# A change to a kernel

A Trainium2 kernel in raw Bass. Each change is traced through the code before it is run; then its result is given, and at the end why.

## The inputs

The reference program's inputs, by name, type and shape:

~~~text
x: float32 [2, 2048, 512]
cond_1024: float32 [2, 512]
L0_cond_Wx: float32 [512, 512]
L0_cond_Wh: float32 [512, 512]
L0_cond_b: float32 [512]
L0_ffn_w1: float32 [2048, 512]
L0_ffn_b1: float32 [2048]
L0_ffn_w2: float32 [512, 2048]
L0_ffn_b2: float32 [512]
~~~

## The kernel

This version passes the check below. Parts that the changes do not touch are left out, as marked.

~~~python
from contextlib import ExitStack
import concourse.bass as bass
from concourse import mybir
ALU = mybir.AluOpType
ACT = mybir.ActivationFunctionType
F32 = mybir.dt.float32
BF16 = mybir.dt.bfloat16
F16 = mybir.dt.float16
U16 = mybir.dt.uint16
I16 = mybir.dt.int16
I32 = mybir.dt.int32
AX_X = mybir.AxisListType.X
AX_XY = mybir.AxisListType.XY
AX_XYZ = mybir.AxisListType.XYZ
P = 128
BATCH, T, D, F = 2, 2048, 512, 2048
KT = D // P
FT = F // P
COLS = P
CHUNKS = COLS // BATCH
STEPS = T // CHUNKS
# ... lines 22 to 24 left out
assert FIXED % 4 == 0 and STEPS % 2 == 0
# ... lines 26 to 29 left out
GTOK = 512
NTOK = BATCH * T
GROUPS = NTOK // GTOK
SLOTS_PER_GROUP = GTOK // COLS
FIRST_GROUP = (STEPS - GUESS) // SLOTS_PER_GROUP
assert FIRST_GROUP * SLOTS_PER_GROUP == STEPS - GUESS == FIXED
X_ORDER = tuple((i + FIRST_GROUP) % GROUPS for i in range(GROUPS))
HALF = GTOK // 2
# ... lines 38 to 42 left out
    step = STEPS - GUESS + (n - GUESS_FROM) // 2
    return step if n >= GUESS_FROM and (n - GUESS_FROM) % 2 == 0 and step < STEPS else None
KEPT, SPILL = 4, 3
LAST = 4
HELD = (8, 9, 10, 11)
PLACE = {0: 0, 1: 1, 2: 2, 3: 3, 5: 0, 6: 1, 7: 2}
SPILLED = (5, 6, 7)
TURNS = (1, 5, 6, 7, 3, 0, 2, LAST)
TOKENS = (5, 3, 6, 4, 7, 0, 1, 2)
def tokens(g):
    return TOKENS[g]
STORED_AT = {1: 1, 5: 0, 6: 3, 7: 0, 3: 3, 0: 0, 2: 2}
Q_SLOT = {6: 5, 7: 4, 3: 0, 0: 1, 2: 2, LAST: 6}
AHEAD = 2
assert GROUPS == KEPT + SPILL + 1
QUARTERS = 4
PAIRS = FT // 2
# ... lines 60 to 69 stand in the diff
ROW_BANK, COUNT_BANK = 7, 7
BESIDE_FIX = {4: (0, 3), 5: (3, 6), 6: (6, 9), 7: (9, 12), 8: (12, 15), 9: (15, 18),
              10: (18, 20), 11: (20, 23), 12: (23, 26)}
def holder_of(i):
    before = [e for e in range(i) if FIRST_BANK[e] == FIRST_BANK[i]]
    return before[-1] if before else None
def first_tile(i):
    return (i + 2) % FT
ACC_RING = 4
LATE = HELD[0]
SCALED_PAIRS = (GROUPS - 1) * PAIRS + LATE // 2
EPS = 1e-8
ROUND = 1.5 * 2.0 ** 23
ACT_MAX = 255.0
W_MIN, W_MAX = -128.0, 127.0
LOWEST = -1.0e30
BITS_UNIT = 2.0 ** -24
HQ_RING = 8
OWN = (0, 4, 8, 12)
Y_RING = KT
# ... lines 90 to 95 left out
def rnn_ffn_program(nc, xT, h0T, wx, wh, bT, w1, b1T, w2, b2T, ident, yT):
    with ExitStack() as ctx:
# ... lines 98 to 101 left out
        arena_words = (STEPS * KT * COLS + (1 + STEPS) * D + FT * GTOK
                       + HQ_RING * GTOK // 2 + GTOK)
        arena = sb("arena", [P, arena_words], F32)
        def part(at, words, dtype=F32):
            area = arena[:, at:at + words]
            return area if dtype == F32 else area.bitcast(dtype)
        xw_words = STEPS * KT * COLS
        xw_area = part(0, xw_words)
        xw = xw_area.rearrange("p (s k c) -> p s k c", s=STEPS, k=KT)
        q_words = GROUPS * KT * GTOK // 2
        q_ints = part(0, q_words, U16).rearrange("p (g k t) -> p g k t", g=GROUPS, k=KT)
        q = part(0, q_words, F16).rearrange("p (g k t) -> p g k t", g=GROUPS, k=KT)
        states_flat = part(xw_words, (1 + STEPS) * D)
# ... lines 115 to 118 left out
        fixed_flat = part(work, fixed_words)
        fixed = fixed_flat.rearrange("p (s k c) -> p s k c", k=KT, c=COLS)
        wx_sb = part(work, 2048).rearrange("p (k n) -> p k n", k=KT)
        w_in = part(work + 2048, 4096).rearrange("p (a n) -> p a n", a=2)
        assert fixed_words == 2048 + 4096
        after_fixed = work + fixed_words
        wh_sb = part(after_fixed, 2048).rearrange("p (k n) -> p k n", k=KT)
        wh_high = part(after_fixed + 2048, 1024, F16).rearrange("p (k n) -> p k n", k=KT)
        guess = part(after_fixed + 3072, 512, F16).rearrange("p (a k c) -> p a k c", a=2, k=KT)
        error = guess
        idle_in = part(after_fixed + 3584, GTOK // 2, BF16)
        seam_diff = part(after_fixed + 3584, 512).rearrange("p (k c) -> p k c", k=KT)
        error_first = part(after_fixed + 3584, GTOK // 2, F16).rearrange("p (k c) -> p k c", k=KT)
        def error_of(t):
            return error_first if t == 0 else error[:, t % 2]
        keep_words = FT * GTOK
        keep_at = xw_words + D - keep_words
        assert keep_at + KEPT * keep_words == work + keep_words
        keep_flat = part(keep_at, KEPT * keep_words)
        keep = keep_flat.rearrange("p (g f t) -> p g f t", g=KEPT, f=FT)
        rings = work + keep_words
        hidden = part(rings, HQ_RING * GTOK // 2, U16).rearrange("p (r t) -> p r t", r=HQ_RING)
        hq = part(rings, HQ_RING * GTOK // 2, F16).rearrange("p (r t) -> p r t", r=HQ_RING)
        q_second_ints = part(rings, KT * GTOK // 2, U16).rearrange("p (k t) -> p k t", k=KT)
        q_second = part(rings, KT * GTOK // 2, F16).rearrange("p (k t) -> p k t", k=KT)
        first_at = xw_words + D
        assert first_at == keep_at + STORED_AT[TURNS[0]] * keep_words
        q_first_ints = part(first_at, KT * GTOK // 2, U16).rearrange("p (k t) -> p k t", k=KT)
        q_first = part(first_at, KT * GTOK // 2, F16).rearrange("p (k t) -> p k t", k=KT)
        u_own = part(rings + HQ_RING * GTOK // 2, GTOK, I16).rearrange(
            "p (r t) -> p r t", r=2)
        last_tiles = FT - len(HELD)
        last_keep = part(0, last_tiles * GTOK).rearrange("p (f t) -> p f t", f=last_tiles)
        xb_pair = [part(at, KT * GTOK).rearrange("p (k t) -> p k t", k=KT)
                   for at in (last_tiles * GTOK, 0)]
        def xb(n):
            return xb_pair[n % 2]
        quarter_words = keep_words // QUARTERS
# ... lines 157 to 176 stand in the diff
        w1_words = sb("w1_words", [P, KT * F // 2], F32)
        w1t = w1_words[:, :].bitcast(F16).rearrange("p (k f) -> p k f", k=KT)
        wx_sums = w1_words[:, 0:4 * 2 * HALF].rearrange("p (i k n) -> p i k n", i=4, k=2)
        w2t = sb("w2t", [P, FT, D], F16)
        w1_ints = w2t
        x_done = x_in[:, X_ORDER[2]:X_ORDER[2] + 2]
        assert X_ORDER[3] == X_ORDER[2] + 1
        w2_ints = x_done.bitcast(F16).rearrange("p g k t -> p (g k t)").rearrange(
            "p (i f) -> p i f", i=KT)
        w2_words = HALF_F * HALF // 2
        assert 4 * w2_words == KT * F // 2
        def w2_part(c, r):
            return w2t[:, c * HALF_F:(c + 1) * HALF_F, r * HALF:(r + 1) * HALF]
        def w2_sum(m):
            area = w1_words[:, m * w2_words:(m + 1) * w2_words].bitcast(F16)
            return area.rearrange("p (f n) -> p f n", f=HALF_F)
        def last_at(f):
# ... lines 194 to 196 left out
        spill = nc.dram_tensor("spill", (SPILL, P, keep_words), F32, kind="Internal").ap()
# ... lines 198 to 307 left out
        spilled = [sem(f"spilled{n}") for n in range(QUARTERS)]
        fetched = [sem(f"fetched{n}") for n in range(QUARTERS)]
# ... lines 310 to 316 left out
        relu_ready = sem("relu_ready")
        own_rounded = sem("own_rounded")
        own_ready = sem("own_ready")
        whole_made = sem("whole_made")
        whole_sums = sem("whole_sums")
        w2_sums = sem("w2_sums")
        quarter_made = sem("quarter_made")
        quarter_taken = sem("quarter_taken")
# ... lines 325 to 327 left out
        y_ready = sem("y_ready")
# ... lines 329 to 332 left out
        xT_v = xT.rearrange("(k p) (g t) -> g p k t", p=P, t=GTOK)
        yT_v = yT.rearrange("(k p) (g t) -> g k p t", p=P, t=GTOK)
        xTk_v = xT.rearrange("(k p) (g t) -> g k p t", p=P, t=GTOK)
# ... lines 336 to 346 left out
        def wx_part(c, r):
            return wx_sb[:, 2 * c:2 * c + 2, r * HALF:(r + 1) * HALF]
        def x_part(i, c, t):
            return x_in[:, X_ORDER[i], 2 * c:2 * c + 2, t * HALF:(t + 1) * HALF]
        def x_sum(i, n):
            if n == 3:
                return x_part(i, 0, 1)
            if i < GROUPS - 2:
                free = xw_area[:, X_ORDER[GROUPS - 2 + i % 2] * KT * GTOK:][:, 0:KT * GTOK]
            else:
                free = x_in[:, X_ORDER[i - (GROUPS - 2)]].rearrange("p k t -> p (k t)")
            at = (1, 2, 4).index(n) * 2 * HALF
            return free[:, at:at + 2 * HALF].rearrange("p (k t) -> p k t", k=2)
# ... lines 360 to 364 left out
        def _(sp):
# ... lines 366 to 370 left out
            def load_x(i, par, first=False):
                if not first:
                    sp.wait_ge(x_landed[par], (i - 2) * 8 if par == 0 else (i - 1) * 8)
                nc.sync.dma_start(x_in[:, X_ORDER[i]], xT_v[X_ORDER[i]]).then_inc(x_landed[par], 16)
            def load_w(g, par, piece):
                sp.wait_ge(w_in_free, g + 1)
# ... lines 377 to 394 left out
            sp.wait_ge(product[3], GROUPS - 1)
            sp.wait_ge(w_in_free, 2 + KT)
# ... lines 397 to 399 left out
            sp.wait_ge(w1_turned, 16 * FT)
            sp.wait_ge(w_in_free, 2 + 2 * KT)
            for i in range(KT):
                nc.sync.dma_start_transpose(w2t[:, :, i * P:(i + 1) * P],
                                            w2_ints[:, i, :]).then_inc(w2_turned, 16)
            piece = keep_words // QUARTERS
            per = PAIRS // QUARTERS
            for s, g in enumerate(SPILLED):
                for n in range(QUARTERS):
                    sp.wait_ge(acc_kept, ACC_RING + TURNS.index(g) * PAIRS + (n + 1) * per)
                    if s > 0:
                        sp.wait_ge(spilled[n], 16 * s)
                    at = STORED_AT[g] * keep_words + n * piece
                    nc.sync.dma_start(spill[s, :, n * piece:(n + 1) * piece],
                                      keep_flat[:, at:at + piece]).then_inc(spilled[n], 16)
            def fetch(k):
                s, n = k // QUARTERS, k % QUARTERS
                if k < 2:
                    sp.wait_ge(relu_ready, PAIRS - len(OWN))
                    sp.wait_ge(own_ready, len(OWN))
# ... lines 420 to 427 stand in the diff
                nc.sync.dma_start(part(places[k], quarter_words),
                                  spill[s, :, n * piece:(n + 1) * piece]).then_inc(fetched[n], 16)
            def store(n):
                for d in range(KT):
                    sp.wait_ge(y_ready, Y_RING + n * KT + d + 1)
                    nc.sync.dma_start(yT_v[tokens(ORDER[n]), d], xb(n)[:, d]).then_inc(y_stored[d], 16)
            def load_again(n):
                for d in range(KT):
                    if n > 1:
                        sp.wait_ge(y_stored[d], (n - 1) * 16)
                    nc.sync.dma_start(xb(n)[:, d], xTk_v[tokens(ORDER[n]), d]).then_inc(xb_landed[n % 2][d], 16)
            sp.wait_ge(acc_ready, GROUPS * PAIRS)
            load_again(0)
            sp.wait_ge(relu_ready, 1)
            sp.wait_ge(own_ready, 1)
            load_again(1)
# ... lines 444 to 453 left out
            for d in range(KT):
                sp.wait_ge(y_stored[d], 16 * GROUPS)
        @block.gpsimd
        def _(pool):
# ... lines 458 to 462 left out
            def x_sums(i):
# ... lines 464 to 466 left out
                elif i > 2:
# ... lines 468 to 470 left out
                done = 4 * (i - 1)
                nc.gpsimd.tensor_tensor(x_sum(i, 1), x_part(i, 0, 1), x_part(i, 0, 0),
                                        ALU.subtract).then_inc(x_sums_ready, 1)
                pool.wait_ge(x_sums_ready, done + 1)
# ... lines 475 to 478 left out
                pool.wait_ge(x_sums_ready, done + 3)
# ... lines 480 to 490 left out
        def _(pe):
            pe.sem_inc(acc_kept, ACC_RING)
            pe.sem_inc(hq_used, HQ_RING)
            pe.sem_inc(y_ready, Y_RING)
            pe.sem_inc(y_half, 1)
            def idle_products(n, at, weights, source):
                for _ in range(n):
                    nc.tensor.matmul(bank[:, at, :], weights, source, start=True, stop=True)
            pe.wait_ge(idle_set, 1)
            idle_products(IDLE_START, 7, idle_in[:, 0:P], idle_in)
            def half_product(n, at, weights, x_half, first=False):
                for k in range(2):
                    for j in range(2):
                        mm = nc.tensor.matmul(bank[:, at, j * HALF:(j + 1) * HALF],
                                              weights[:, k, j * P:(j + 1) * P], x_half[:, k, :],
# ... lines 506 to 512 left out
                    elif k == 0 and guess_of(n) is not None:
# ... lines 514 to 545 left out
            def main_pass(first):
                with pe.Fori(0, STEPS // 2) as half:
                    s = half * 2
# ... lines 549 to 665 left out
            def keep_going(n, at=IDLE_BANK):
                idle_products(n, at, w2t[:, 0, 0:P], w2t[:, 0, 0:GTOK])
# ... lines 668 to 674 left out
            def unchecked_product(n, made):
                i, k = n // KT, n % KT
                mm = first_product(first_tile(i), k, q_first, FIRST_BANK[i])
                if i % 2 == 1 and k == KT - 1:
                    mm.then_inc(made, 1)
# ... lines 680 to 708 left out
            def first_pair(states_in, pair, made, last=False):
# ... lines 710 to 714 left out
                mm.then_inc(made, 1)
            def first_products(turn, states_in, last=False):
                for pair in range(PAIRS):
                    pe.wait_ge(acc_kept, turn * PAIRS + pair + 1)
# ... lines 719 to 727 left out
            def repair(r):
                pe.wait_ge(acc_kept, ACC_RING + PAIRS)
# ... lines 730 to 736 left out
            def first_again():
# ... lines 738 to 745 left out
                pe.wait_ge(kept_again, PAIRS)
# ... lines 747 to 750 left out
            for pair in range(SECOND_UNCHECKED, PAIRS):
# ... lines 752 to 755 left out
                else:
                    pe.wait_ge(acc_kept, PAIRS + pair + 1)
# ... lines 758 to 766 left out
            all_kept = ACC_RING + GROUPS * PAIRS - len(HELD) // 2
# ... lines 768 to 775 left out
            nc.tensor.matmul(bank[:, HIDDEN_BANK, P:P + 1], ones[:, :], stat_row[:, 0:1], start=True,
                             stop=True).then_inc(hid_spread, 1)
            keep_going(IDLE_HIDDEN[2], SPARE_BANK)
            pe.wait_ge(acc_kept, all_kept)
            pe.wait_ge(scales1_ready, 1)
            def second_product(g, f, d):
                return nc.tensor.matmul(bank[:, 4 + d, :], w2t[:, f, d * P:(d + 1) * P],
                                        hq[:, f % HQ_RING, :], start=(f == 0), stop=(f == FT - 1))
            def wait_hidden(g, f):
                first = f - f % 2
                mine = sum(o < first for o in OWN)
                if first in OWN:
                    pe.wait_ge(own_ready, g * len(OWN) + mine + 1)
                else:
                    pe.wait_ge(relu_ready, g * (PAIRS - len(OWN)) + first // 2 - mine + 1)
            def opening_products(g):
                for f in range(2):
# ... lines 793 to 799 stand in the diff
                for f in range(2):
                    second_product(g, f, KT - 1).then_inc(hq_used, 1)
            def last_products(g):
                for d in range(KT):
                    for f in range(FT - TOGETHER, FT):
                        if d == 0:
                            wait_hidden(g, f)
                        mm = second_product(g, f, d)
                        if d == KT - 1:
                            mm.then_inc(hq_used, 1)
                    if d < KT - 1:
                        mm.then_inc(y_acc, 1)
            def second_products(g):
                opening_products(g)
                for f in range(2, FT - TOGETHER):
                    wait_hidden(g, f)
                    for d in range(KT):
                        mm = second_product(g, f, d)
                    mm.then_inc(hq_used, 1)
                last_products(g)
            def quarter_product(at, weights, hidden_quarter, first=False):
# ... lines 821 to 850 stand in the diff
                else:
                    second_products(PLAIN.index(n))
        @block.scalar
        def _(act):
            x0_v = xTk_v[X_ORDER[0]]
            for k in range(KT):
                nc.scalar.dma_start(x_in[:, X_ORDER[0], k, :], x0_v[k]).then_inc(x0_in[k], 16)
            act.wait_ge(small_in, 32)
            def keep_direct(j):
                act.wait_ge(xw_acc, j + 1)
                first = X_ORDER[0] * SLOTS_PER_GROUP
                nc.scalar.activation(xw[:, first:first + SLOTS_PER_GROUP, j, :],
                                     bank[:, j, :].rearrange("p (s c) -> p s c", c=COLS),
                                     ACT.Identity, bias=b_sb[:, j:j + 1]).then_inc(xw_kept, 1)
            def keep_half(i, r, t, kept):
                out = xw_part(i, r, t)
                for j in range(2):
                    nc.scalar.activation(
                        out[:, :, j, :], bank[:, chain_bank(i), j * HALF:(j + 1) * HALF].rearrange(
# ... lines 870 to 961 left out
            def early_steps(first):
                with act.Fori(0, FIXED // 2) as half:
                    s = half * 2
# ... lines 965 to 985 left out
            def keep_tile(out, f, at, cols=slice(0, GTOK)):
                return nc.scalar.activation(out[:, cols], bank[:, at, cols], ACT.Identity,
                                            bias=bq1[:, f:f + 1], scale=s1_bits[:, f:f + 1])
            def keep_first(i, cols=slice(0, GTOK)):
                f = first_tile(i)
                return keep_tile(keep[:, STORED_AT[TURNS[0]], f, :], f, FIRST_BANK[i], cols)
            early_steps(0)
            covered = X_ORDER[2] * SLOTS_PER_GROUP
            with act.Fori(FIXED // 2, covered // 2) as half:
                for par in range(2):
                    late_step(0, half * 2 + par, par)
            act.wait_ge(w2_turned, 16 * KT)
            with act.Fori(covered // 2, STEPS // 2 - 1) as half:
                for par in range(2):
                    late_step(0, half * 2 + par, par)
# ... lines 1001 to 1012 left out
            for t in range(1, FIXED + 1):
# ... lines 1014 to 1016 left out
                if t == 7:
                    act.wait_ge(sums_scale_ready, 1)
                    act.wait_ge(acc_ready, 1)
                    keep_first(0, slice(0, HALF))
                elif t == 8:
                    keep_first(0, slice(HALF, GTOK)).then_inc(first_kept, 1)
                elif t == 9:
                    keep_first(1, slice(0, HALF))
                elif t == 10:
                    keep_first(1, slice(HALF, GTOK)).then_inc(acc_kept, 1)
                elif t == 11:
# ... lines 1028 to 1030 left out
            first_pairs_kept(2, PAIRS)
            act.wait_ge(flag_ready, 1)
            def repair(r):
                early_steps(r * STEPS)
                with act.Fori(FIXED // 2, STEPS // 2) as half:
                    for par in range(2):
                        late_step(r * STEPS, half * 2 + par, par)
                act.wait_ge(flag_ready, r + 1)
                act.sem_inc(flag_seen, 1)
            def kept_once_more():
                act.wait_ge(scales_again, 1)
                for pair in range(PAIRS):
# ... lines 1043 to 1045 left out
                act.wait_ge(made_again, PAIRS + SECOND_UNCHECKED)
# ... lines 1047 to 1053 left out
            for turn, g in enumerate(TURNS[:-1]):
# ... lines 1055 to 1057 left out
                staged = [s for s, h in enumerate(SPILLED)
                          if STORED_AT[h] == at and TURNS.index(h) < turn]
# ... lines 1060 to 1063 left out
                for pair in range(PAIRS):
                    act.wait_ge(acc_ready, turn * PAIRS + pair + 1)
                    if turn >= 2:
                        act.wait_ge(kept_seen, (turn - 2) * PAIRS + pair + 1)
                    if staged and pair % (PAIRS // QUARTERS) == 0:
                        act.wait_ge(spilled[pair * QUARTERS // PAIRS], (staged[-1] + 1) * 16)
                    f = 2 * pair
                    keep_pair(keep[:, at, f:f + 2, :], f)
            for pair in range(PAIRS):
                f = 2 * pair
                if f not in HELD:
                    act.wait_ge(acc_ready, (GROUPS - 1) * PAIRS + pair + 1)
# ... lines 1076 to 1080 left out
            def hidden_source(g, f):
                if g == LAST:
                    return last_pair(f)
                return fetched_pair(g, f) if g in SPILLED else keep[:, g, f:f + 2, :]
            def ring_pair(i, f):
                g = ORDER[PLAIN[i]]
                if g in SPILLED:
                    act.wait_ge(fetched[f // QUARTERS], (SPILLED.index(g) + 1) * 16)
                act.wait_ge(hq_used, i * FT + f + 2)
                if g == LAST and f in HELD:
                    for e in range(2):
                        made = nc.scalar.activation(
                            hidden[:, (f + e) % HQ_RING, :], bank[:, (f + e) % 8, :], ACT.Relu,
                            bias=bias1[:, f + e:f + e + 1], scale=scale1[:, f + e:f + e + 1])
                else:
                    made = nc.scalar.activation(hidden[:, f % HQ_RING:f % HQ_RING + 2, :],
                                                hidden_source(g, f), ACT.Relu,
                                                scale=s_hid_inv[:, 0:1])
                made.then_inc(relu_ready, 1)
            def whole_pairs(i, first, end):
                g = ORDER[BY_QUARTERS[i]]
# ... lines 1102 to 1108 stand in the diff
                act.wait_ge(hq_used, HQ_RING + i * FT + FT)
                act.wait_ge(y_ready, Y_RING + PLAIN[i] * KT)
                nc.scalar.mul(y_scaled[:, :], bank[:, 4 + d, :],
                              s2_bits[:, d:d + 1]).then_inc(y_half, 1)
            ring_pair(0, 2)
            ring_pair(0, 6)
            whole_pairs(0, 0, 2)
            act.wait_ge(scales2_ready, 1)
            ring_pair(0, 10)
            whole_pairs(0, 2, 4)
            ring_pair(0, 14)
            whole_pairs(0, 4, 6)
            ring_pair(1, 2)
            scale_output(0)
            ring_pair(1, 6)
# ... lines 1124 to 1137 stand in the diff
                ins.then_inc(link, 1)
                dve.wait_ge(link, value)
            nc.vector.memset(idle_in, 0.0).then_inc(idle_set, 1)
            nc.vector.memset(seam_over[:, 3:4], 0.0)
            dve.sem_inc(w_in_free, 2)
            W_LINKS = 6
            def begin_integers(g, scales, inverses, absmax, first, n, halfway=None):
                par = g % 2
                dve.wait_ge(w_landed[par], g * 8 + (16 - 8 * par))
                src = w_in[:, par, :].rearrange("p (a d) -> p a d", a=n)
                cols = slice(first, first + n)
                linked(nc.vector.tensor_reduce(absmax[:, cols], src, AX_X, ALU.max,
                                               apply_absolute_value=True), w_link, g * W_LINKS + 1)
                linked(nc.vector.tensor_scalar(scales[:, cols], absmax[:, cols], EPS, 1.0 / W_MAX,
                                               ALU.max, ALU.mult), w_link, g * W_LINKS + 2)
                linked(nc.vector.reciprocal(inverses[:, cols], scales[:, cols]), w_link,
                       g * W_LINKS + 3)
# ... lines 1155 to 1256 left out
            def early_steps(first):
                with dve.Fori(0, FIXED // 2) as half:
                    s = half * 2
# ... lines 1260 to 1262 left out
            def late_steps(first, until):
                with dve.Fori(FIXED // 2, until // 2) as half:
                    s = half * 2
# ... lines 1266 to 1308 left out
            def state_scale(link, done):
                linked(nc.vector.tensor_scalar(s_in[:, :], bank[:, SCALE_BANK, 0:1], EPS,
                                               1.0 / ACT_MAX, ALU.max, ALU.mult), link, done + 1)
                linked(nc.vector.reciprocal(s_in_inv[:, :], s_in[:, :]), link, done + 2)
# ... lines 1313 to 1316 left out
            def check_seams(r):
                base = (r - 1) * SEAM_LINKS + 3
                done = (r + 1) * (STEPS * KT) + KT
# ... lines 1320 to 1329 left out
                dve.wait_ge(state_ready, done - 1)
                largest(0, KT - 1, 0)
                dve.wait_ge(state_ready, done)
# ... lines 1333 to 1338 left out
            def group_states(g):
                at = tokens(g) * (KT * GTOK)
                if tokens(g) < FIRST_GROUP:
                    group = fixed_flat[:, at:at + KT * GTOK]
                else:
                    group = states_flat[:, at + D:at + D + KT * GTOK]
# ... lines 1345 to 1375 left out
            def beside_step(t):
# ... lines 1377 to 1379 left out
                elif t == 2:
# ... lines 1381 to 1383 left out
                elif t == 3:
                    quantise_first(1, q_ready)
                    quantise_first(2, q_ready)
                elif t == 4:
                    quantise_first(3, q_ready)
                    scale_of_sums(chain)
                elif t == 5:
                    bits_of_sums(chain)
                    bias_steps(chain, b1_sb, s1_inv, t1)
                elif t == 6:
# ... lines 1394 to 1442 left out
            def scaled_again():
# ... lines 1444 to 1448 left out
                dve.wait_ge(acc_ready, PAIRS + SECOND_UNCHECKED)
                dve.wait_ge(acc_kept, ACC_RING + PAIRS)
# ... lines 1451 to 1461 left out
                dve.wait_ge(kept_again, PAIRS)
# ... lines 1463 to 1466 left out
            for turn, g in enumerate(TURNS):
                if turn + AHEAD < GROUPS:
                    quantise_ahead(turn + AHEAD)
                for pair in range(LATE // 2 if g == LAST else PAIRS):
                    f = first_tile(2 * pair) if turn == 0 else 2 * pair
                    dve.wait_ge(acc_kept, ACC_RING + turn * PAIRS + pair + 1)
                    source = last_pair(f) if g == LAST else keep[:, STORED_AT[g], f:f + 2, :]
# ... lines 1474 to 1476 left out
            for f, width in ((LATE, 2), (LATE + 2, 2), (LATE + 4, 2), (LATE + 6, 1), (LATE + 7, 1)):
                if f == FT - 2:
                    dve.wait_ge(half_ready, 1)
                else:
                    dve.wait_ge(acc_ready, (GROUPS - 1) * PAIRS + f // 2 + 1)
# ... lines 1482 to 1486 left out
            dve.wait_ge(acc_seen, PAIRS - HELD[0] // 2)
# ... lines 1488 to 1499 left out
            def output(i, tiles, last=False):
                n = PLAIN[i]
                for d in tiles:
                    dve.wait_ge(xb_ready, n * KT + d + 1)
                    if d == KT - 1 and not last:
                        dve.wait_ge(y_half, 1 + i + 1)
                        nc.vector.tensor_tensor(xb(n)[:, d], y_scaled[:, :], xb(n)[:, d],
                                                ALU.add).then_inc(y_ready, 1)
                        continue
                    if d < KT - 1:
                        dve.wait_ge(y_acc, i * (KT - 1) + d + 1)
                    else:
                        dve.wait_ge(hq_used, HQ_RING + i * FT + FT)
                    nc.vector.scalar_tensor_tensor(
                        out=xb(n)[:, d], in0=bank[:, 4 + d, :], scalar=s2_bits[:, d:d + 1],
                        in1=xb(n)[:, d], op0=ALU.mult, op1=ALU.add).then_inc(y_ready, 1)
            def ring_pair(i, f):
                g = ORDER[PLAIN[i]]
                if g in SPILLED:
                    dve.wait_ge(fetched[f // QUARTERS], (SPILLED.index(g) + 1) * 16)
                if g == LAST and f in HELD:
                    for e in range(2):
                        nc.vector.tensor_scalar(u_own[:, e, :], bank[:, (f + e) % 8, :],
                                                scale1[:, f + e:f + e + 1], bias1[:, f + e:f + e + 1],
                                                ALU.mult, ALU.add).then_inc(own_rounded, 1)
                    dve.wait_ge(own_rounded, 2)
                    dve.wait_ge(hq_used, i * FT + f + 2)
                    nc.vector.tensor_scalar(hidden[:, f % HQ_RING:f % HQ_RING + 2, :], u_own[:, :, :],
                                            0.0, ACT_MAX, ALU.max, ALU.min).then_inc(own_ready, 1)
                    return
                dve.wait_ge(hq_used, i * FT + f + 2)
                if g == LAST:
                    source = last_pair(f)
                else:
                    source = fetched_pair(g, f) if g in SPILLED else keep[:, g, f:f + 2, :]
                nc.vector.tensor_scalar(hidden[:, f % HQ_RING:f % HQ_RING + 2, :], source,
                                        s_hid_inv[:, :], 0.0, ALU.mult,
                                        ALU.max).then_inc(own_ready, 1)
            def w2_sum_made(m, a, b, op):
                if m in (1, 3):
                    dve.wait_ge(w2_sums, m)
# ... lines 1541 to 1557 stand in the diff
                if made > 1:
                    dve.wait_ge(quarter_taken, TAKEN * i + min(made - 1, TAKEN))
                for j in range(2):
                    d = 2 * r + j
                    dve.wait_ge(xb_ready, n * KT + d + 1)
                    block = xb(n)[:, d, t * HALF:(t + 1) * HALF]
                    added = nc.vector.scalar_tensor_tensor(
                        out=block, in0=bank[:, at, j * HALF:(j + 1) * HALF],
                        scalar=s2_bits[:, d:d + 1], in1=block, op0=ALU.mult, op1=ALU.add)
                    if done is y_ready:
                        added.then_inc(y_ready, 1)
                if done is quarter_taken:
                    added.then_inc(quarter_taken, 1)
            ring_pair(0, OWN[0])
            ring_pair(0, OWN[1])
            chain(nc.vector.tensor_scalar(s2[:, :], w2_scale[:, :], s_hid[:, :], None, ALU.mult))
            chain(nc.vector.reciprocal(s2_inv[:, :], s2[:, :]))
            chain(nc.vector.tensor_scalar(s2_bits[:, :], s2[:, :], 1.0 / BITS_UNIT, None, ALU.mult))
            bias_steps(chain, b2_sb, s2_inv, t2)
            quantised_bias(chain, bq2, b2_sb, s2, t2)
            chain(nc.vector.tensor_scalar(scale1[:, :], s1_bits[:, :], s_hid_inv[:, :], None, ALU.mult))
            chain(nc.vector.tensor_scalar(bias1[:, :], bq1[:, :], s_hid_inv[:, :], None, ALU.mult))
            dve.sem_inc(scales2_ready, 1)
            ring_pair(0, OWN[2])
            w2_sum_made(0, w2_part(0, 1), w2_part(1, 1), ALU.add)
            ring_pair(0, OWN[3])
            w2_sum_made(1, w2_sum(0), w2_part(0, 0), ALU.subtract)
            ring_pair(1, OWN[0])
            output(0, range(KT - 1))
            ring_pair(1, OWN[1])
            output(0, range(KT - 1, KT))
            ring_pair(1, OWN[2])
# ... lines 1590 to 1614 stand in the diff
    import concourse.bacc as bacc
    from concourse.bass_utils import run_bass_kernel_spmd
    def steps_first(a):
        a = np.asarray(a).reshape(BATCH, CHUNKS, STEPS, D)
        return np.ascontiguousarray(a.transpose(3, 2, 1, 0).reshape(D, NTOK))
    def by_partition(a, tiles):
        return np.ascontiguousarray(np.asarray(a).reshape(tiles, P).T)
    h0 = np.asarray(inputs["cond_1024"]).T.reshape(KT, P, BATCH).transpose(1, 0, 2)
    arrays = {
        "x_t": steps_first(inputs["x"]),
        "h0_t": np.ascontiguousarray(h0),
        "wx": np.ascontiguousarray(inputs["L0_cond_Wx"]),
        "wh": np.ascontiguousarray(inputs["L0_cond_Wh"]),
        "b_t": by_partition(inputs["L0_cond_b"], KT),
        "w1": np.ascontiguousarray(inputs["L0_ffn_w1"]),
        "b1_t": by_partition(inputs["L0_ffn_b1"], FT),
        "w2": np.ascontiguousarray(inputs["L0_ffn_w2"]),
# ... lines 1632 to 1642 left out
~~~

## The check

Each version is built for the chip and then run in the instruction-level simulator with its race detector on. The run must end, and the outputs must be finite and agree with the reference within bounds. A version can fail by a data race, a semaphore race, a deadlock, NaN or inf, wrong values, a read of memory that it has not written, or a refusal by the build. The simulator fills memory that was never written with NaN and refuses most reads of bytes that still belong to an earlier tile.

## Change 1, to the kernel above

~~~diff
--- before.py
+++ after.py
@@ -60,10 +60,13 @@
 LAST_TURN = GROUPS - 1
 SECOND_UNCHECKED = 2
 ORDER = (LAST, 3, 0, 5, 1, 6, 2, 7)
-BY_QUARTERS = (2, 4, 6)
-PLAIN = (0, 1, 3, 5, 7)
+BY_QUARTERS = (2, 4, 5, 6)
+PLAIN = (0, 1, 3, 7)
 HALF_F = FT // 2
-CHAIN_BANK, PLAIN_BANK, OTHER_BANK = 0, 1, 2
+QUARTER_BANKS = ((0, 1, 2), (0, 1, 2), (4, 5, 6), (0, 1, 2))
+STRIDED = 6
+BORROWED = 0
+assert ORDER[BY_QUARTERS[2]] == STRIDED and ORDER[BY_QUARTERS[0]] == BORROWED
 TAKEN = 5
 FIRST_BANK = (0, 1, 2, 3, 0, 1, 6, 4, 5, 2, 3, 0, 1, 6, 4, 5)
 SCALE_ROW_BANK, SCALE_BANK = 0, 1
@@ -157,20 +160,30 @@
         assert KT * GTOK == quarter_words and last_tiles * GTOK == 3 * quarter_words
         places = ([quarter_words, 2 * quarter_words]
                   + [keep_at + 3 * keep_words + n * quarter_words for n in range(QUARTERS)]
-                  + [keep_at + n * quarter_words for n in range(QUARTERS)]
+                  + [keep_at + n * quarter_words for n in range(2)]
+                  + [quarter_words, 2 * quarter_words]
                   + [keep_at + keep_words + n * quarter_words for n in range(2)])
         def fetched_pair(g, f):
             at = places[SPILLED.index(g) * QUARTERS + f // QUARTERS] + f % QUARTERS * GTOK
             return part(at, 2 * GTOK).rearrange("p (e t) -> p e t", e=2)
+        def strided_at(f):
+            return places[SPILLED.index(STRIDED) * QUARTERS + f // QUARTERS] + f % QUARTERS * GTOK
+        assert strided_at(QUARTERS) == strided_at(0) + quarter_words
+        assert strided_at(3 * QUARTERS) == strided_at(2 * QUARTERS) + quarter_words
         def whole_ints(g, pair):
-            return part(keep_at + g * keep_words + pair * GTOK, GTOK, U16).rearrange(
-                "p (e t) -> p e t", e=2)
+            at = strided_at(2 * pair) if g == STRIDED else keep_at + g * keep_words + pair * GTOK
+            return part(at, GTOK, U16).rearrange("p (e t) -> p e t", e=2)
         def whole_part(g, c, t):
+            if g == STRIDED:
+                half = part(strided_at(c * HALF_F), HALF_F * GTOK, F16)
+                half = half.rearrange("p (a z) -> p a z", a=HALF_F // 2)[:, :, 0:2 * GTOK]
+                return half.rearrange("p a (e t u) -> p a e t u", e=2, t=2)[:, :, :, t, :]
             half = part(keep_at + g * keep_words + c * HALF_F * GTOK // 2, HALF_F * GTOK // 2, F16)
-            return half.rearrange("p (f t u) -> p f t u", f=HALF_F, t=2)[:, :, t, :]
+            return half.rearrange("p (a e t u) -> p a e t u", e=2, t=2, u=HALF)[:, :, :, t, :]
         def whole_sum(g, m):
-            at = keep_at + g * keep_words + keep_words // 2 + (m - 1) * HALF_F * HALF // 2
-            return part(at, HALF_F * HALF // 2, F16).rearrange("p (f u) -> p f u", f=HALF_F)
+            home = BORROWED if g == STRIDED else g
+            at = keep_at + home * keep_words + keep_words // 2 + (m - 1) * HALF_F * HALF // 2
+            return part(at, HALF_F * HALF // 2, F16).rearrange("p (a e u) -> p a e u", e=2, u=HALF)
         y_scaled = part((last_tiles + KT) * GTOK, GTOK)
         assert (last_tiles + KT + 1) * GTOK <= keep_at
         assert Q_SLOT[LAST] * KT * GTOK // 2 >= last_tiles * GTOK
@@ -420,8 +433,13 @@
                 elif k < 2 + QUARTERS:
                     sp.wait_ge(relu_ready, 2 * (PAIRS - len(OWN)))
                     sp.wait_ge(own_ready, 2 * len(OWN))
+                elif k < 2 * QUARTERS:
+                    sp.wait_ge(quarter_made, 7)
+                elif k < 2 + 2 * QUARTERS:
+                    sp.wait_ge(relu_ready, 2 * (PAIRS - len(OWN)) + 2)
+                    sp.wait_ge(own_ready, 2 * len(OWN) + 2)
                 else:
-                    sp.wait_ge(quarter_made, 7 if k < 2 + 2 * QUARTERS else 14)
+                    sp.wait_ge(quarter_made, 14)
                 sp.wait_ge(spilled[n], 16 * SPILL)
                 if s > 0:
                     sp.wait_ge(fetched[n], 16 * s)
@@ -793,7 +811,9 @@
                     wait_hidden(g, f)
                     for d in range(KT - 1):
                         if f == 0:
-                            if g > 0:
+                            if g == len(PLAIN) - 1:
+                                pe.wait_ge(y_ready, Y_RING + (BY_QUARTERS[2] + 1) * KT)
+                            elif g > 0:
                                 pe.wait_ge(y_ready, Y_RING + PLAIN[g - 1] * KT + d + 1)
                         second_product(g, f, d)
                 pe.wait_ge(y_half, g + 1)
@@ -821,30 +841,36 @@
                 for f in range(HALF_F):
                     for j in range(2):
                         mm = nc.tensor.matmul(bank[:, at, j * HALF:(j + 1) * HALF],
-                                              weights[:, f, j * P:(j + 1) * P], hidden_quarter[:, f, :],
+                                              weights[:, f, j * P:(j + 1) * P],
+                                              hidden_quarter[:, f // 2, f % 2, :],
                                               start=(first and f == 0 and j == 0),
                                               stop=(f == HALF_F - 1), skip_group_check=True)
                 mm.then_inc(quarter_made, 1)
             def products_by_quarters(i):
                 g = ORDER[BY_QUARTERS[i]]
                 pe.wait_ge(whole_made, (i + 1) * PAIRS)
-                if i > 0:
-                    pe.wait_ge(y_ready, Y_RING + (BY_QUARTERS[i - 1] + 1) * KT)
-                quarter_product(CHAIN_BANK, w2_part(0, 0), whole_part(g, 0, 0), first=True)
-                quarter_product(PLAIN_BANK, w2_part(1, 0), whole_part(g, 1, 0), first=True)
+                chain_at, plain_at, other_at = QUARTER_BANKS[i]
+                if i == 1:
+                    pe.wait_ge(y_ready, Y_RING + (BY_QUARTERS[0] + 1) * KT)
+                elif i == 2:
+                    pe.wait_ge(y_ready, Y_RING + (PLAIN[2] + 1) * KT)
+                elif i == 3:
+                    pe.wait_ge(y_ready, Y_RING + (BY_QUARTERS[1] + 1) * KT)
+                quarter_product(chain_at, w2_part(0, 0), whole_part(g, 0, 0), first=True)
+                quarter_product(plain_at, w2_part(1, 0), whole_part(g, 1, 0), first=True)
                 pe.wait_ge(w2_sums, 2)
                 pe.wait_ge(whole_sums, 4 * i + 3)
                 pe.wait_ge(quarter_taken, TAKEN * i + 1)
-                quarter_product(CHAIN_BANK, w2_sum(1), whole_sum(g, 2))
-                quarter_product(OTHER_BANK, w2_sum(0), whole_sum(g, 1), first=True)
+                quarter_product(chain_at, w2_sum(1), whole_sum(g, 2))
+                quarter_product(other_at, w2_sum(0), whole_sum(g, 1), first=True)
                 pe.wait_ge(w2_sums, 4)
                 pe.wait_ge(quarter_taken, TAKEN * i + 3)
-                quarter_product(CHAIN_BANK, w2_sum(2), whole_sum(g, 3))
+                quarter_product(chain_at, w2_sum(2), whole_sum(g, 3))
                 pe.wait_ge(quarter_taken, TAKEN * i + 4)
-                quarter_product(OTHER_BANK, w2_sum(3), whole_part(g, 1, 1))
+                quarter_product(other_at, w2_sum(3), whole_part(g, 1, 1))
                 pe.wait_ge(whole_sums, 4 * i + 4)
                 pe.wait_ge(quarter_taken, TAKEN * i + 5)
-                quarter_product(CHAIN_BANK, w2_part(1, 1), whole_sum(g, 4))
+                quarter_product(chain_at, w2_part(1, 1), whole_sum(g, 4))
             for n in range(GROUPS):
                 if n in BY_QUARTERS:
                     products_by_quarters(BY_QUARTERS.index(n))
@@ -1102,7 +1128,9 @@
                 for pair in range(first, end):
                     if pair > 0:
                         act.wait_ge(whole_made, i * PAIRS + pair)
-                    nc.scalar.activation(whole_ints(g, pair), keep[:, g, 2 * pair:2 * pair + 2, :],
+                    if g in SPILLED:
+                        act.wait_ge(fetched[2 * pair // QUARTERS], (SPILLED.index(g) + 1) * 16)
+                    nc.scalar.activation(whole_ints(g, pair), hidden_source(g, 2 * pair),
                                          ACT.Relu, scale=s_hid_inv[:, 0:1]).then_inc(whole_made, 1)
             def scale_output(i):
                 d = KT - 1
@@ -1124,14 +1152,18 @@
             whole_pairs(0, 6, 8)
             ring_pair(1, 10)
             ring_pair(1, 14)
-            for i in range(len(BY_QUARTERS)):
-                ring_pair(i + 2, 2)
-                scale_output(i + 1)
-                ring_pair(i + 2, 6)
-                if i + 1 < len(BY_QUARTERS):
-                    whole_pairs(i + 1, 0, PAIRS)
-                ring_pair(i + 2, 10)
-                ring_pair(i + 2, 14)
+            ring_pair(2, 2)
+            scale_output(1)
+            ring_pair(2, 6)
+            whole_pairs(1, 0, PAIRS)
+            ring_pair(2, 10)
+            ring_pair(2, 14)
+            whole_pairs(2, 0, PAIRS // 2)
+            scale_output(2)
+            whole_pairs(2, PAIRS // 2, PAIRS)
+            whole_pairs(3, 0, PAIRS)
+            for f in (2, 6, 10, 14):
+                ring_pair(3, f)
         @block.vector
         def _(dve):
             def linked(ins, link, value):
@@ -1541,17 +1573,20 @@
                 nc.vector.tensor_tensor(w2_sum(m), a, b, op).then_inc(w2_sums, 1)
             def difference(g, m, a, b):
                 nc.vector.tensor_tensor(whole_sum(g, m), a, b, ALU.subtract).then_inc(whole_sums, 1)
-            def first_sums(i):
+            def hidden_sum(i, m):
                 g = ORDER[BY_QUARTERS[i]]
-                dve.wait_ge(whole_made, (i + 1) * PAIRS)
-                difference(g, 1, whole_part(g, 0, 1), whole_part(g, 0, 0))
-                difference(g, 3, whole_part(g, 1, 1), whole_part(g, 0, 1))
-            def second_sums(i):
-                g = ORDER[BY_QUARTERS[i]]
-                dve.wait_ge(whole_sums, 4 * i + 1)
-                difference(g, 2, whole_part(g, 1, 1), whole_sum(g, 1))
-                dve.wait_ge(whole_sums, 4 * i + 3)
-                difference(g, 4, whole_part(g, 1, 0), whole_sum(g, 2))
+                if m == 1:
+                    dve.wait_ge(whole_made, i * PAIRS + PAIRS // 2)
+                    difference(g, 1, whole_part(g, 0, 1), whole_part(g, 0, 0))
+                elif m == 3:
+                    dve.wait_ge(whole_made, (i + 1) * PAIRS)
+                    difference(g, 3, whole_part(g, 1, 1), whole_part(g, 0, 1))
+                elif m == 2:
+                    dve.wait_ge(whole_sums, 4 * i + 1)
+                    difference(g, 2, whole_part(g, 1, 1), whole_sum(g, 1))
+                else:
+                    dve.wait_ge(whole_sums, 4 * i + 3)
+                    difference(g, 4, whole_part(g, 1, 0), whole_sum(g, 2))
             def take(i, made, r, t, at, done):
                 n = BY_QUARTERS[i]
                 dve.wait_ge(quarter_made, 7 * i + made)
@@ -1590,25 +1625,54 @@
             w2_sum_made(2, w2_part(0, 0), w2_part(0, 1), ALU.subtract)
             w2_sum_made(3, w2_part(1, 0), w2_sum(1), ALU.subtract)
             ring_pair(1, OWN[3])
-            first_sums(0)
-            second_sums(0)
-            for i in range(len(BY_QUARTERS)):
-                output(i + 1, range(KT))
-                take(i, 1, 0, 0, CHAIN_BANK, quarter_taken)
-                take(i, 2, 0, 0, PLAIN_BANK, quarter_taken)
-                ring_pair(i + 2, OWN[0])
-                take(i, 3, 0, 1, CHAIN_BANK, quarter_taken)
-                take(i, 4, 1, 1, OTHER_BANK, quarter_taken)
-                ring_pair(i + 2, OWN[1])
-                take(i, 5, 1, 1, CHAIN_BANK, quarter_taken)
-                take(i, 6, 0, 1, OTHER_BANK, y_ready)
-                take(i, 7, 1, 0, CHAIN_BANK, y_ready)
-                ring_pair(i + 2, OWN[2])
-                if i + 1 < len(BY_QUARTERS):
-                    first_sums(i + 1)
-                ring_pair(i + 2, OWN[3])
-                if i + 1 < len(BY_QUARTERS):
-                    second_sums(i + 1)
+            for m in (1, 3, 2, 4):
+                hidden_sum(0, m)
+            def take_chain(i, made, r, t, done=quarter_taken):
+                take(i, made, r, t, QUARTER_BANKS[i][0], done)
+            def take_plain(i):
+                take(i, 2, 0, 0, QUARTER_BANKS[i][1], quarter_taken)
+            def take_other(i, made, r, t, done=quarter_taken):
+                take(i, made, r, t, QUARTER_BANKS[i][2], done)
+            output(1, range(KT))
+            take_chain(0, 1, 0, 0)
+            take_plain(0)
+            ring_pair(2, OWN[0])
+            take_chain(0, 3, 0, 1)
+            take_other(0, 4, 1, 1)
+            ring_pair(2, OWN[1])
+            take_chain(0, 5, 1, 1)
+            take_other(0, 6, 0, 1, y_ready)
+            take_chain(0, 7, 1, 0, y_ready)
+            ring_pair(2, OWN[2])
+            hidden_sum(1, 1)
+            hidden_sum(1, 3)
+            ring_pair(2, OWN[3])
+            hidden_sum(1, 2)
+            hidden_sum(1, 4)
+            output(2, range(KT))
+            for i in (1, 2):
+                take_chain(i, 1, 0, 0)
+                take_plain(i)
+                hidden_sum(i + 1, 1)
+                take_chain(i, 3, 0, 1)
+                take_other(i, 4, 1, 1)
+                hidden_sum(i + 1, 3)
+                take_chain(i, 5, 1, 1)
+                hidden_sum(i + 1, 2)
+                take_other(i, 6, 0, 1, y_ready)
+                take_chain(i, 7, 1, 0, y_ready)
+                hidden_sum(i + 1, 4)
+            take_chain(3, 1, 0, 0)
+            take_plain(3)
+            ring_pair(3, OWN[0])
+            take_chain(3, 3, 0, 1)
+            take_other(3, 4, 1, 1)
+            ring_pair(3, OWN[1])
+            take_chain(3, 5, 1, 1)
+            take_other(3, 6, 0, 1, y_ready)
+            take_chain(3, 7, 1, 0, y_ready)
+            ring_pair(3, OWN[2])
+            ring_pair(3, OWN[3])
             output(len(PLAIN) - 1, range(KT), last=True)
 def kernel(**inputs):
     import numpy as np
~~~

### Trace

1. The hunks, in order.
- Constants: position 5 of `ORDER` (group 6, `STRIDED`) moves from `PLAIN` to `BY_QUARTERS`; `QUARTER_BANKS` gives i=2 banks 4, 5, 6; `BORROWED = 0`.
- `places`: entries 8 and 9 move to `quarter_words` and `2 * quarter_words`; `whole_ints`, `whole_part`, `whole_sum` each get a case for `STRIDED`, and `whole_part` and `whole_sum` get 4-D views.
- `fetch(k)`: new waits for k=8,9 (`relu_ready`, `own_ready`); k=6,7 keep `quarter_made` 7.
- `opening_products`: new `y_ready` wait for the last plain group.
- `quarter_product`, `products_by_quarters`: index `[:, f // 2, f % 2, :]`, banks per i, `y_ready` waits per i.
- `whole_pairs`: `fetched` wait, source `hidden_source`.
- ScalarE order unrolled.
- `hidden_sum(i, m)` replaces `first_sums`, `second_sums`.
- VectorE order unrolled.

2. Places. `quarter_words` = 2048, `keep_words` = 8192. The count of STEPS: CHUNKS 64, STEPS 32, `xw_words` 16384, `keep_at` = 16384+512-8192 = 8704. `places` has 2+4+2+2+2 = 12 entries. k=0,1: 2048, 4096. k=2..5: keep slot 3. k=6,7: keep slot 0, lower half. k=8,9: 2048, 4096. k=10,11: keep slot 1, lower half.
Group 5 (s=0) uses k=0..3, group 6 (s=1) k=4..7, group 7 (s=2) k=8..11. For group 6, `strided_at(0)` = places[4], `strided_at(4)` = places[5] = places[4]+2048; `strided_at(8)` = places[6], `strided_at(12)` = places[7]. Both asserts hold, as does `ORDER[5] == 6`, `ORDER[2] == 0`.

3. Strided views. `whole_ints(6, pair)` writes 512 words at `strided_at(2*pair)`, the first half of its own 1024-word source: pair 0 at places[4], pair 1 at +1024, pair 7 at places[7]+1024. `whole_part` for c takes 4096 words as 8192 F16, `a`=4 blocks of 2048 F16 (1024 words), keeps the first 1024 F16 and splits e, t, u=256. Element (a, e) is tile f = 2a+e, matching `f // 2, f % 2`. The matmul operand is a [128, 256] F16 SBUF slice; VectorE operands have three free dimensions. In the ScalarE op, the U16 output at byte 2i trails the F32 input at byte 4i, the same overlap as pair 0 of a kept group. The non-strided view `(a e t u)` has 4096 F16, a=4, and names the same bytes as before.

4. Borrowed sums. `whole_sum(6, m)` lies at `keep_at + 4096 + (m-1)*1024`, the upper half of slot 0, which held group 0's sums. k=8,9 no longer land there. Is group 0's last reader finished? `hidden_sum(2, 1)` follows `take_chain(1, 1, ...)` on VectorE, which waits `quarter_made` ≥ 8; TensorE completes matmuls in order, so all seven products of i=0 are done. Slot 0's lower half is filled by k=6,7 after `quarter_made` 7; product 7 waited `whole_sums` ≥ 4, so VectorE's reads of that half are complete too.

5. k=8,9 overwrite group 5's quarters 0 and 1 (f 0..7). Readers are `ring_pair(2, f)`: ScalarE f=2, 6, VectorE f=0, 4. `relu_ready` counts 4 per plain group: 8 after i=1, then 9 (f=2), 10 (f=6). The wait is 2·4+2 = 10. `own_ready` 10 is `ring_pair(2, OWN[1])`, f=4. Both match.
`xb_pair` sits at 6144 and 0, each 2048 words; `y_scaled` at 8192. Neither touches 2048..6143.
k=4,5 enter slot 3's upper half after `relu_ready` 8 and `own_ready` 8, when group 3 is consumed; its lower half holds group 5's quarters 2, 3. k=10,11 enter slot 1's lower half after `quarter_made` 14; group 1's sums are in the upper half. No overlap of live data appears.

6. Does the SP queue block? The order of `fetch`, `store`, `load_again` on SP (lines 444 to 453) is left out. The printed waits can only be compared with the old ones. k=8,9 formerly needed `quarter_made` 7, reached at VectorE's `take_other(0, 6)` neighbourhood; now they need `own_ready` 10, which precedes `take_chain(0, 5)`, and `relu_ready` 10, needing `fetched[1]` 16 and `hq_used` ≥ 40, the end of plain group 1 (8+32). These come no later in the dataflow than the old condition. k=10,11 are unchanged at 14, and group 7 is consumed only in `ring_pair(3, ·)`.

7. `y_ready` counts: base 4, plus 4 per position in VectorE order: output 0 (n=0), output 1 (n=1), takes i=0 (n=2), output 2 (n=3), i=1 (n=4), i=2 (n=5), i=3 (n=6), last output (n=7). Each quarter group raises it 2+2. Order by n holds, so `store(n)` waits are met in sequence.

8. Banks. i=1 (banks 0-2) waits 16, end of takes for n=2. i=2 (banks 4-6) waits 4+4·4 = 20, end of `output(2)`; that covers banks 4-6 reads and the `y_scaled` add after `y_half`. i=3 (banks 0-2) waits 4+5·4 = 24, end of i=1's takes. The last plain group opens banks 4-6 after 4+6·4 = 28, end of i=2's takes. Bank 7 waits `y_half` ≥ 4: 1 plus `scale_output` 0, 1, 2. `first=True` clears a whole bank as before, and each chain, plain and other stays in its own bank. While TensorE writes 4-6 for i=2, VectorE may read 0-2 for i=1: different banks.

9. `quarter_taken` and `whole_sums`. Five takes per group raise `quarter_taken`, giving 5i+1..5i+5. Can increments of group i+1 meet a wait of group i? All come from VectorE in program order, so each value has one producer. `whole_sums` order stays 1, 3, 2, 4 per group: values 4i+1..4i+4. `hidden_sum(i,2)` waits 4i+1, `hidden_sum(i,4)` waits 4i+3; TensorE waits 4i+3 and 4i+4. `hidden_sum(i, 1)` reads only c=0, pairs 0..3, covered by `whole_made` ≥ 8i+4.

10. Cycle test, ScalarE against VectorE. `hidden_sum(2, 1)` needs `whole_made` 20, `whole_pairs(2, 0, 4)`, needing `fetched[0]`, `fetched[1]` 32 (k=4,5). `scale_output(2)` follows and needs `hq_used` 56 and `y_ready` 16; plain group 2 depends on `ring_pair(2, ·)`, all earlier on both engines. `output(2)` needs `y_half` 4 from it; ScalarE reaches it without anything after `output(2)`. `hidden_sum(2, 3)` needs 24, from k=6,7. `hidden_sum(3, 1)` and `(3, 3)` need 28 and 32 from `whole_pairs(3, ·)` on kept group 2, with only self-waits. TensorE i=2 needs `whole_sums` 11, made before `take_other(1, 6)`, and 12, made after `take_chain(1, 7)`, before i=2's takes. i=3 likewise.

11. Ring for the last group. `ring_pair(3, 0)` waits `hq_used` 50, met. `ring_pair(3, 8)` waits 58, which needs TensorE's opening of n=7; that comes after i=3's products, and on VectorE all i=3 takes precede it. `ring_pair(3, 0)`, `(3, 4)` need k=8,9 (`fetched` 48), issued early. `wait_hidden(3, f)` uses `own_ready` 13.. and `relu_ready` 13.., matching four plain groups. The last `output` waits `y_acc` 10..12 and `hq_used` 72.

12. Weighing. No printed wait is short and no cycle forms among printed lines. The riskiest new accesses are the fetches k=8,9 over group 5's quarters, closed by `sp.wait_ge(relu_ready, 2 * (PAIRS - len(OWN)) + 2)` with its `own_ready` twin, and the banks 4-6 reuse, closed by the `y_ready` waits of 20 and 28. The SP order and the `xb_ready` producer are unseen; a hang there is the main remaining possibility. The forecast is a pass.

Verdict before the run: it passes the check (chance of passing: 77 in 100).

### Result

The version failed with a data race.

~~~text
RaceCondition: Single-core race (core 0)
WRITE(arena) without proper synchronization with prior op READ(arena) which is Activation instruction #441, but this WRITE is only synchronized with Activation instructions through #440.
Prior Instruction I-4423 : ACT Activation wait:S[whole_made]>=12 out=[dt.uint16@arena_set+37888:[[88064, 128], [1, 1024]]] in=[dt.float32@arena_set+20992:[[44032, 128], [1, 1024]], 0, dt.float32@s_hid_inv_set:[[1, 128], [1, 1]], 0] func=ActivationFunctionType.Relu  update:S[whole_made]++1
Current Instruction I-5827 : DVE TensorTensor wait:S[whole_made]>=12 out=[dt.float16@arena_set+41984:[[88064, 128], [1, 2048]]] in=[dt.float16@arena_set+34048:[[88064, 128], [512, 8], [1, 256]], dt.float16@arena_set+33792:[[88064, 128], [512, 8], [1, 256]]] op=AluOpType.subtract  update:S[whole_sums]++1
~~~

## Trying a fix

The message names a VectorE subtract, released at `whole_made` 12, writing `arena` while Activation #441 may still read it. In words, group 1's `whole_sum(1, 1)` starts at 41984 / 2 = 20992 = 8704 + 8192 + 4096 and spans 1024 words. Pair 4 (`i=1`) reads `keep[:, 1, 8:10, :]`, exactly those words, and makes the thirteenth increment. The new wait `i * PAIRS + PAIRS // 2` covers the subtract's inputs, pairs 0 to 3, but not its output; step 9 judged the inputs only. Groups 0 and 2 have the same slip. Sum 3 waits for all pairs, and sums 2 and 4 follow it. Group 6 puts its sums in slot 0, away from its sources. A repair needs one more count except for `STRIDED`; waiting for all pairs would give up more of the early start.

~~~diff
--- before.py
+++ after.py
@@ -1577,5 +1577,5 @@
                 g = ORDER[BY_QUARTERS[i]]
                 if m == 1:
-                    dve.wait_ge(whole_made, i * PAIRS + PAIRS // 2)
+                    dve.wait_ge(whole_made, i * PAIRS + PAIRS // 2 + (g != STRIDED))
                     difference(g, 1, whole_part(g, 0, 1), whole_part(g, 0, 0))
                 elif m == 3:
~~~

Counts 5, 13 and 29 put pair 4's read before sum 1 is written for groups 0, 1 and 2; group 6 keeps 20. Pair 4 waits for nothing that VectorE does after these sums, and the later `hidden_sum(i, 3)` already needs all eight pairs, so no new cycle appears. The remaining risk is a second fault hidden by the first, chiefly the left-out order of fetches, stores and loads on SP. A pass is likely. Chance of passing: 80 in 100.

The patched version passed the check.

The run confirms that the added count removes the reported race at i=1 and that no second fault shows in the simulator; the patched version was not run on a chip. It cures the fault and still releases sum 1 without counting pairs 5 to 7. At i=3 the same count closes the same overlap, though no run tested that case alone. At i=0 the count was low too, but the section above goes too far in giving group 0 the same slip, because the order was already there. VectorE's `ring_pair(1, OWN[3])` waits for `hq_used` 30, which needs ScalarE's `ring_pair(1, 2)`, and that follows pair 4 of group 0 on ScalarE. The feared hang on the SP queue did not appear.

## Why change 1 failed

The rule comes from the code: a write has to be ordered after the last reader or writer of its output's bytes on another engine as well as after the makers of its inputs, and where no other wait gives that order, the count that releases the write must give it. Before the change, `first_sums` waited `(i + 1) * PAIRS`, which covered both. The Trainium skill's "Trainium Architecture — The Big Picture" says that engines synchronize only through semaphores, so on a chip ScalarE could read overwritten words (not run).

The trace in hindsight. Step 9 went wrong: "`hidden_sum(i, 1)` reads only c=0, pairs 0..3, covered by `whole_made` ≥ 8i+4." That holds for the inputs, but the step never examined the output.

Step 4 checked the destination of `whole_sum` only for group 6. Step 5 noted "group 1's sums are in the upper half" and closed with "No overlap of live data appears", without asking when ScalarE finishes reading that half. Setting the offset `keep_words // 2` in `whole_sum` beside `keep[:, g, f:f + 2, :]` at f=8 gives word 4096 of the slot in both cases. The diff also showed the removed wait `(i + 1) * PAIRS`.

Step 10 recorded the value 28 for `hidden_sum(3, 1)` only as a deadlock test and missed the same overlap; the patched version waits for 29 there. Step 12's "No printed wait is short" is false.

To carry over. When a change lowers a semaphore wait to what an instruction's inputs need, compute the address of its output too, find the last access to those bytes on another engine, and check that some wait still orders the write after it. This matters most where scratch results reuse the unread part of a buffer being converted in place, and each case of a shared helper needs its own check.
